# A change to a kernel

A Trainium2 kernel in raw Bass. Each change is traced through the code before it is run; then its result is given, and at the end why.

## The inputs

From the reference program:

~~~python
kernel_name = 'mk_vit_tower_cls_d1_tok_img1024_r4_01a92c'
~~~

The reference program's inputs, by name, type and shape:

~~~text
x: float32 [16, 96, 96, 3]
cls_tok: float32 [1, 1, 256]
L0_tok_W_proj: float32 [256, 768]
L0_tok_b_proj: float32 [256]
L0_tok_pos_emb: float32 [36, 256]
L0_attn_Wq: float32 [256, 256]
L0_attn_Wk: float32 [256, 256]
L0_attn_Wv: float32 [256, 256]
L0_attn_Wo: float32 [256, 256]
L0_attn_bo: float32 [256]
L0_attn_betas: float32 [1, 4, 1, 1]
L0_attn_mem: float32 [4, 64, 64]
L0_attn_z: float32 [4, 64, 1]
L0_ffn_ln_gamma: float32 [256]
L0_ffn_ln_beta: float32 [256]
L0_ffn_router_w: float32 [8, 256]
L0_ffn_w12: float32 [8, 2048, 256]
L0_ffn_w3: float32 [8, 256, 1024]
~~~

## The kernel

This version passes the check below. Parts that the changes do not touch are left out, as marked.

~~~python
from contextlib import ExitStack
import numpy as np
import concourse.bass as bass
from concourse import mybir
F32 = mybir.dt.float32
F32R = mybir.dt.float32r
U32 = mybir.dt.uint32
ALU = mybir.AluOpType
ACT = mybir.ActivationFunctionType
AX_X = mybir.AxisListType.X
P = 128
D = 256
KD = D // P
IMAGES, SIDE, PATCH, CHANNELS = 16, 96, 16, 3
NPATCH = (SIDE // PATCH) ** 2
S = NPATCH + 1
T = IMAGES * S
KE = PATCH * PATCH * CHANNELS // P
IMG_PER_GROUP = P // S
G_ROWS = IMG_PER_GROUP * S
GROUPS = -(-T // G_ROWS)
ROWS = [min(G_ROWS, T - g * G_ROWS) for g in range(GROUPS)]
HEADS, HD = 4, 64
HALF = T // 2
EXPERTS, TOPK = 8, 2
F = 1024
FC = F // P
CAP = -(-T * TOPK * 5 // (4 * EXPERTS))
CW = 192
TAIL = CW - P
PAIRS = EXPERTS // 2
EPS = 1e-5
W12_PARTS = 4
W12_PART = KD * 2 * F // W12_PARTS
FAR = 4096.0
MASKED = -3.0e38
def vit_tower(nc, xT, wpT, pos_bias_cls, wqkvoT, bo, betas, mem_diag, z4, gamma, beta, routerT, w12T, w3T,
              c_sel, c_mask, c_before, c_ident, c_slots, c_token, c_dup, c_head, out):
    with ExitStack() as ctx:
        def sb(name, shape, dt=F32):
            return ctx.enter_context(nc.sbuf_tensor(name, shape, dt))
        def sem(name):
            return ctx.enter_context(nc.semaphore(name))
        bank = [ctx.enter_context(nc.psum_tensor(f"bank{i}", [P, 512], F32)) for i in range(8)]
        ident = sb("ident", [P, P])
# ... lines 46 to 69 left out
        def split_buffers(b):
            return [sb(f"{n}_{b}", [P, size], F32R) for n, size in
                    (("w12_hi", KD * 2 * F), ("w12_lo", KD * 2 * F), ("w3_hi", FC * D), ("w3_lo", FC * D))]
        w_split = [split_buffers(0)]
        dense = ExitStack()
        def sb1(name, shape, dt=F32):
            return dense.enter_context(nc.sbuf_tensor(name, shape, dt))
        sel = sb1("sel", [NPATCH + 2, T])
        pbc = sb1("pbc", [NPATCH + 2, D])
        mask = sb1("mask", [G_ROWS, G_ROWS])
        before = sb1("before", [G_ROWS, G_ROWS])
        ones = sb1("ones", [G_ROWS, G_ROWS])
        x_flat = sb1("x_flat", [P, GROUPS * KE * G_ROWS])
        x_sb = x_flat[:, :].rearrange("p (g k c) -> p g k c", g=GROUPS, k=KE)
        x_taken = [0]
        def in_x_space(rows, a, b, c):
            start = x_taken[0]
            x_taken[0] += a * b * c
            return x_flat[0:rows, start:start + a * b * c].rearrange("p (a b c) -> p a b c", a=a, b=b)
        wp_sb = sb1("wp_sb", [P, KE, D])
# ... lines 90 to 93 left out
        router_sb = sb1("router_sb", [P, KD, EXPERTS])
        mem_bd = sb1("mem_bd", [P, 2, P])
        z_sb = sb1("z_sb", [P, 2, HEADS])
        head_rows = sb1("head_rows", [HEADS, 2, P])
        gate = sb1("gate", [G_ROWS, HEADS])
        keep = sb1("keep", [G_ROWS, HEADS])
        h = sb1("h", [G_ROWS, GROUPS, D])
# ... lines 101 to 104 left out
        kT = sb1("kT", [P, 2, T])
        qneg = sb1("qneg", [P, 2, T])
        sqT = sb1("sqT", [P, 2, T])
        memT = qneg
        den = sb1("den", [G_ROWS, GROUPS, HEADS])
        denT = sb1("denT", [HEADS, T])
        memgate = in_x_space(P, 1, 2, HALF)[:, 0]
        scores = in_x_space(G_ROWS, 2, HEADS, G_ROWS)
        probs = in_x_space(G_ROWS, 2, HEADS, G_ROWS)
        probsT = in_x_space(G_ROWS, 2, HEADS, G_ROWS)
        negmax = sb1("negmax", [G_ROWS, GROUPS, HEADS])
# ... lines 116 to 141 left out
        in_embed = sem("in_embed")
        in_x = [sem(f"in_x{g}") for g in range(GROUPS)]
        in_ident = sem("in_ident")
        in_attn = sem("in_attn")
        in_ffn = sem("in_ffn")
        consts_set = sem("consts_set")
        embed_done = sem("embed_done")
        h_copied = sem("h_copied")
# ... lines 150 to 166 left out
        den_done = sem("den_done")
        denT_in_psum = sem("denT_in_psum")
        denT_done = sem("denT_done")
        mem_in_psum = sem("mem_in_psum")
        memgate_done = sem("memgate_done")
        mem_done = sem("mem_done")
        s_in_psum = sem("s_in_psum")
        masked = sem("masked")
        max_done = sem("max_done")
        exp_done = sem("exp_done")
        pn_done = sem("pn_done")
# ... lines 178 to 221 left out
        def cols(g):
            return slice(g * G_ROWS, g * G_ROWS + ROWS[g])
        WIDE = [(m, n) for m in range(2) for n in range(2)]
        def half(n):
            return slice(n * HALF, (n + 1) * HALF)
        S_BANK = ((0, 1), (2, 3))
        PT_BANK = 4
        PV_BANK, WO_BANK = 5, 6
        ROUTER_BANK = 7
        PLACE_BANK = 3
        block = ctx.enter_context(nc.Block())
        @block.sync
        def _(sp):
# ... lines 235 to 237 left out
            for s in range(2):
                sp.sem_inc(yw_done[s], 1)
            sp.sem_inc(hid_lo_done, 4)
            sp.dma_start(sel[:, :], c_sel).then_inc(in_embed, 16)
            sp.dma_start(pbc[:, :], pos_bias_cls).then_inc(in_embed, 16)
            for g in range(GROUPS):
                sp.dma_start(x_sb[:, g, :, :], xT[g]).then_inc(in_x[g], 16)
            sp.dma_start(mask[:, :], c_mask).then_inc(in_attn, 16)
            sp.dma_start(bo_b[:, :], bo.partition_broadcast(G_ROWS)).then_inc(in_attn, 16)
            sp.dma_start(gate[:, :], betas.partition_broadcast(G_ROWS)).then_inc(in_attn, 16)
            sp.dma_start(z_sb[:, :, :], z4).then_inc(in_attn, 16)
            sp.dma_start(mem_bd[:, :, :], mem_diag).then_inc(in_attn, 16)
            sp.dma_start(head_rows[:, :, :], c_head).then_inc(in_attn, 16)
            for b in range(2):
                sp.dma_start(w12[b][:, :], w12T[b]).then_inc(w12_in[b], 16)
                sp.dma_start(w3[b][:, :], w3T[b]).then_inc(w3_in[b], 16)
                if b == 0:
                    sp.dma_start(gamma_b[:, :], gamma.partition_broadcast(G_ROWS)).then_inc(in_ffn, 16)
# ... lines 256 to 276 left out
        def _(pe):
            E_BANK, T_BANK, V_BANK = (0, 1), (2, 3), (4, 5)
            def embed(g):
                R = ROWS[g]
                if g == 0:
                    pe.wait_ge(in_embed, 48)
                if g >= 2:
                    pe.wait_ge(h_copied, g - 1)
                o = bank[E_BANK[g % 2]][0:R, 0:D]
                pe.matmul(o, sel[:, cols(g)], pbc[:, :], start=True, stop=False)
                pe.wait_ge(in_x[g], 16)
                for k in range(KE):
                    mm = pe.matmul(o, x_sb[:, g, k, 0:R], wp_sb[:, k, :], start=False, stop=(k == KE - 1))
                mm.then_inc(embed_done, 1)
            def turn_hn(g):
                R = ROWS[g]
                if g == 0:
                    pe.wait_ge(in_ident, 16)
                pe.wait_ge(hn_done, g + 1)
                if g >= 2:
                    pe.wait_ge(hnT_done, g - 1)
                for k in range(KD):
                    tr = pe.transpose(bank[T_BANK[g % 2]][:, k * P:k * P + R], hn[0:R, g, k * P:(k + 1) * P], ident[0:R, 0:R])
                tr.then_inc(hnT_in_psum, 1)
            def value(g):
                R = ROWS[g]
# ... lines 303 to 318 left out
            QK_BANK = (0, 1, 6, 7)
# ... lines 320 to 328 left out
            def memory_den():
                pe.wait_ge(v_done, GROUPS)
                for g in range(GROUPS):
                    R = ROWS[g]
                    for m in range(2):
                        if g == 0 or cols(g - 1).stop <= HALF < cols(g).stop:
                            pe.wait_ge(sq_done, (1 if g == 0 else 2) + 2 * m)
                        mm = pe.matmul(bank[4][0:R, g * HEADS:(g + 1) * HEADS], sqT[:, m, cols(g)], z_sb[:, m, :],
                                       start=(m == 0), stop=(m == 1))
                mm.then_inc(den_in_psum, 1)
            def memory_turn():
                pe.wait_ge(den_done, 1)
                for g in range(GROUPS):
                    R = ROWS[g]
                    b, c = g // (GROUPS // 2), g % (GROUPS // 2) * G_ROWS
                    tr = pe.transpose(bank[4 + b][0:HEADS, c:c + R], den[0:R, g, :], ident[0:R, 0:R])
                tr.then_inc(denT_in_psum, 1)
            def memory():
                pe.wait_ge(denT_done, 2)
                for n, (m, hf) in enumerate(WIDE):
                    if n == 0:
                        pe.wait_ge(k_done, 4)
                    if n >= 2:
                        pe.wait_ge(mem_done, n - 1)
                    pe.matmul(bank[4 + n % 2][:, 0:HALF], head_rows[:, m, :], denT[:, half(hf)], start=True, stop=True)
                    pe.matmul(bank[6 + n % 2][:, 0:HALF], mem_bd[:, m, :], sqT[:, m, half(hf)],
                              start=True, stop=True).then_inc(mem_in_psum, 1)
            def score(g):
                R = ROWS[g]
                if g >= 2:
                    pe.wait_ge(masked, 2 * g - 2)
                for hd in range(HEADS):
                    rows = slice(HD * (hd % 2), HD * (hd % 2) + HD)
                    mm = pe.matmul(bank[S_BANK[g % 2][hd % 2]][0:R, (hd // 2) * R:(hd // 2 + 1) * R], qT[rows, hd // 2, cols(g)],
                                   kT[rows, hd // 2, cols(g)], start=True, stop=True)
                mm.then_inc(s_in_psum, 1)
            def turn_probs(g):
                R = ROWS[g]
                pe.wait_ge(pn_done, g + 1)
                if g == 0:
                    pe.wait_ge(mem_done, 4)
                if g >= 1:
                    pe.wait_ge(pT_done, g)
                for hd in range(HEADS):
                    tr = pe.transpose(bank[PT_BANK][0:R, hd * R:(hd + 1) * R], probs[0:R, g % 2, hd, 0:R], ident[0:R, 0:R])
                tr.then_inc(pT_in_psum, 1)
            def attend(g):
                R = ROWS[g]
                pe.wait_ge(pT_done, g + 1)
                if g >= 1:
                    pe.wait_ge(ao_done, g)
                for hd in range(HEADS):
                    rows = slice(HD * (hd % 2), HD * (hd % 2) + HD)
                    mm = pe.matmul(bank[PV_BANK][rows, (hd // 2) * R:(hd // 2 + 1) * R],
                                   v_sb[0:R, g, hd * HD:(hd + 1) * HD], probsT[0:R, g % 2, hd, 0:R], start=True, stop=True)
                mm.then_inc(pv_done, 1)
            def project(g):
                R = ROWS[g]
                pe.wait_ge(ao_done, g + 1)
                if g >= 1:
                    pe.wait_ge(h2_done, g)
                for k in range(2):
                    mm = pe.matmul(bank[WO_BANK][0:R, 0:D], aoT[:, g % 2, k, 0:R], w_sb[:, 3, k, :],
                                   start=(k == 0), stop=(k == 1))
                mm.then_inc(wo_done, 1)
            def turn_xn(g):
                R = ROWS[g]
                pe.wait_ge(xn_done, g + 1)
                if g >= 1:
                    pe.wait_ge(logits_read, g)
                for k in range(KD):
                    tr = pe.transpose(bank[ROUTER_BANK][:, k * P:k * P + R], xn[0:R, g, k * P:(k + 1) * P], ident[0:R, 0:R])
                tr.then_inc(xnT_in_psum, 1)
            def route(g):
                R = ROWS[g]
                pe.wait_ge(xnT_done, g + 1)
                for k in range(KD):
                    mm = pe.matmul(bank[ROUTER_BANK][0:R, 2 * P:2 * P + EXPERTS], xnT[:, g % 2, k, 0:R],
                                   router_sb[:, k, :], start=(k == 0), stop=(k == KD - 1))
                mm.then_inc(logits_in_psum, 1)
            memory_den()
            pe.wait_ge(k_done, 4)
            score(0)
            memory_turn()
            memory()
            for t in range(GROUPS + 6):
                if 5 <= t <= GROUPS + 4:
                    route(t - 5)
                if t + 1 < GROUPS:
                    score(t + 1)
                if 1 <= t <= GROUPS:
                    turn_probs(t - 1)
                if 2 <= t <= GROUPS + 1:
                    attend(t - 2)
                if 3 <= t <= GROUPS + 2:
                    project(t - 3)
                if 4 <= t <= GROUPS + 3:
                    turn_xn(t - 4)
            pe.wait_ge(hot_done, 1)
            for g in range(GROUPS - 1):
                later = GROUPS - 1 - g
# ... lines 430 to 432 left out
            mm = pe.matmul(bank[PLACE_BANK][0:G_ROWS, 0:GROUPS * EXPERTS], before[:, :],
                           hot[:, :, :].rearrange("p g e -> p (g e)"), start=False, stop=True, skip_group_check=True)
            mm.then_inc(count_done, 1)
            def gather(i, b):
                pe.wait_ge(pick_done, 2 * i + b + 1)
                for k in range(KD):
                    for part, x in enumerate((xn_hi, xn_lo)):
                        for g in range(GROUPS):
                            R = ROWS[g]
                            mm = pe.matmul(bank[4 + k][:, part * CW:(part + 1) * CW], x[0:R, g, k * P:(k + 1) * P],
                                           pick[0:R, g, :], start=(g == 0), stop=(g == GROUPS - 1))
                    mm.then_inc(gather_done, 1)
            def slot_info(i, b):
                for s in range(2):
                    o = bank[5][:, 2 * CW + 4 * s:2 * CW + 4 * s + 4]
                    for g in range(GROUPS):
                        R = ROWS[g]
# ... lines 450 to 484 left out
            def expert(i, b, last):
                pe.wait_ge(xb_done, 2 * (2 * i + b) + 2)
                slot_info(i, b)
                gate_up(i, b)
                if not last:
                    gather(i + b, 1 - b)
                down(i, b)
# ... lines 492 to 501 left out
        def _(act):
            act.dma_start(wp_sb[:, :, :], wpT).then_inc(in_embed, 16)
            act.dma_start(ident[:, :], c_ident).then_inc(in_ident, 16)
            act.dma_start(w_sb[:, :, :, :], wqkvoT).then_inc(in_attn, 16)
            def copy_h(g):
                R = ROWS[g]
                act.wait_ge(embed_done, g + 1)
                act.activation(h[0:R, g, :], bank[g % 2][0:R, 0:D], ACT.Copy).then_inc(h_copied, 1)
            def copy_hnT(g):
                R = ROWS[g]
                act.wait_ge(hnT_in_psum, g + 1)
                act.activation(hnT[:, :, cols(g)], bank[2 + g % 2][:, 0:2 * P].rearrange("p (k c) -> p k c", k=KD)[:, :, 0:R],
                               ACT.Copy).then_inc(hnT_done, 1)
            def copy_v(g):
                R = ROWS[g]
                act.wait_ge(v_in_psum, g + 1)
                act.activation(v_sb[0:R, g, :], bank[4 + g % 2][0:R, 0:D], ACT.Copy).then_inc(v_done, 1)
            for t in range(GROUPS + 2):
                if t < GROUPS:
                    copy_h(t)
                if 1 <= t <= GROUPS:
                    copy_hnT(t - 1)
                if t >= 2:
                    copy_v(t - 2)
            act.wait_ge(in_attn, 112)
            act.activation(gate[:, :], gate[:, :], ACT.Exp, scale=-1.0).then_inc(gate_exp, 1)
            QK_BANK = (0, 1, 6, 7)
            for n, (m, hf) in enumerate(WIDE):
# ... lines 530 to 536 left out
            def split_w12(i, b, parts):
                for n in parts:
                    if n == 0:
                        act.wait_ge(w12_in[b], 16 * i + 16)
                    piece = slice(n * W12_PART, (n + 1) * W12_PART)
                    act.activation(w_split[b][0][:, piece], w12[b][:, piece], ACT.Copy).then_inc(w12_hi_done, 1)
            def softmax(t):
                R = ROWS[t]
                act.wait_ge(max_done, t + 1)
                if t >= 2:
                    act.wait_ge(pT_in_psum, t - 1)
                for hd in range(HEADS):
                    a = act.activation(probs[0:R, t % 2, hd, 0:R], scores[0:R, t % 2, hd, 0:R], ACT.Exp,
                                       bias=negmax[0:R, t, hd:hd + 1], accum_out=psums[0:R, t, hd:hd + 1])
                a.then_inc(exp_done, 1)
            def copy_probsT(g):
                R = ROWS[g]
                act.wait_ge(pT_in_psum, g + 1)
                if g >= 2:
                    act.wait_ge(pv_done, g - 1)
                act.activation(probsT[0:R, g % 2, :, 0:R], bank[PT_BANK][0:R, 0:HEADS * R].rearrange("p (h c) -> p h c", h=HEADS),
                               ACT.Copy).then_inc(pT_done, 1)
            def split_xn(g):
                R = ROWS[g]
                act.wait_ge(xn_done, g + 1)
                act.activation(xn_hi[0:R, g, :], xn[0:R, g, :], ACT.Copy).then_inc(xn_hi_done, 1)
            def copy_xnT(g):
                R = ROWS[g]
                act.wait_ge(xnT_in_psum, g + 1)
                if g >= 2:
                    act.wait_ge(logits_in_psum, g - 1)
                act.activation(xnT[:, g % 2, :, 0:R], bank[ROUTER_BANK][:, 0:2 * P].rearrange("p (k c) -> p k c", k=KD)[:, :, 0:R],
                               ACT.Copy).then_inc(xnT_done, 1)
            act.wait_ge(denT_in_psum, 1)
            first = GROUPS // 2 * G_ROWS
            act.activation(denT[:, 0:first], bank[4][0:HEADS, 0:first], ACT.Copy).then_inc(denT_done, 1)
            act.activation(denT[:, first:T], bank[5][0:HEADS, 0:T - first], ACT.Copy).then_inc(denT_done, 1)
            for n in range(len(WIDE)):
                act.wait_ge(mem_in_psum, n + 1)
                if n >= 2:
                    act.wait_ge(mem_done, n - 1)
                act.activation(memgate[:, n % 2, :], bank[4 + n % 2][:, 0:HALF], ACT.Copy).then_inc(memgate_done, 1)
            for t in range(GROUPS + 6):
                if 5 <= t <= GROUPS + 4:
                    copy_xnT(t - 5)
                if t < GROUPS:
                    softmax(t)
                if 1 <= t <= GROUPS:
                    copy_probsT(t - 1)
                if 4 <= t <= GROUPS + 3:
                    split_xn(t - 4)
                if t < W12_PARTS:
                    split_w12(0, 0, (t,))
            act.wait_ge(gap_done, 1)
            act.activation(e1[:, :], gap[:, :], ACT.Exp).then_inc(e1_done, 1)
            def take_tokens(i, b):
                for k in range(KD):
                    act.wait_ge(gather_done, 2 * (2 * i + b) + k + 1)
                    act.activation(xb[:, k, :, :], bank[4 + k][:, 0:2 * CW].rearrange("p (b c) -> p b c", b=2),
                                   ACT.Copy).then_inc(xb_done, 1)
            def expert(i, b, last):
                for fc in range(FC + 1):
# ... lines 599 to 622 left out
        def _(dve):
            steps = [0]
            def then(ins):
                steps[0] += 1
                ins.then_inc(dve_step, 1)
                dve.wait_ge(dve_step, steps[0])
            dve.memset(minus_half[:, :], -0.5).then_inc(consts_set, 1)
            dve.memset(ones[:, :], 1.0)
            dve.memset(logits[:, :, :], 0.0)
            dve.memset(top[:, :, :], 0.0)
            dve.memset(top_i[:, :, :], 0)
            dve.memset(den[:, :, :], 1.0)
            then(dve.memset(info[:, :, :, :].bitcast(F32), 0.0))
            def norm1(g):
                R = ROWS[g]
                dve.wait_ge(rstd1_done, g + 1)
                dve.tensor_scalar(hn[0:R, g, :], h[0:R, g, :], mv1[0:R, g, 0:1], rstd1[0:R, g:g + 1],
                                  ALU.subtract, ALU.mult).then_inc(hn_done, 1)
            for g in range(GROUPS):
                R = ROWS[g]
                dve.wait_ge(h_copied, g + 1)
                then(dve.bn_stats(stats[0:R, g, :], h[0:R, g, :]))
                then(dve.bn_aggr(mv1[0:R, g, :], stats[0:R, g, :]))
                dve.tensor_scalar(var1[0:R, g:g + 1], mv1[0:R, g, 1:2], EPS, None, ALU.add).then_inc(var1_done, 1)
                norm1(g)
            dve.wait_ge(gate_exp, 1)
            then(dve.tensor_scalar(gate[:, :], gate[:, :], 1.0, None, ALU.add))
            then(dve.reciprocal(gate[:, :], gate[:, :]))
            then(dve.tensor_scalar(keep[:, :], gate[:, :], -1.0, 1.0, ALU.mult, ALU.add))
            for n, (m, hf) in enumerate(WIDE):
                dve.wait_ge(q_done, n + 1)
                dve.tensor_scalar(qneg[:, m, half(hf)], qT[:, m, half(hf)], 0.0, None, ALU.min).then_inc(qneg_done, 1)
            for n, (m, hf) in enumerate(WIDE):
                dve.wait_ge(qexp_done, n + 1)
                dve.scalar_tensor_tensor(out=sqT[:, m, half(hf)], in0=qT[:, m, half(hf)], scalar=0.0,
                                         in1=qneg[:, m, half(hf)], op0=ALU.max, op1=ALU.add).then_inc(sq_done, 1)
            def mask_and_max(g):
                R = ROWS[g]
                dve.wait_ge(s_in_psum, g + 1)
                if g >= 2:
                    dve.wait_ge(exp_done, g - 1)
                for hh in range(2):
                    dve.tensor_tensor(scores[0:R, g % 2, hh::2, 0:R],
                                      bank[S_BANK[g % 2][hh]][0:R, 0:2 * R].rearrange("p (h c) -> p h c", h=2),
                                      mask[0:R, 0:R].unsqueeze(1).broadcast_to([R, 2, R]), ALU.add).then_inc(masked, 1)
                dve.wait_ge(masked, 2 * g + 2)
                then(dve.tensor_reduce(negmax[0:R, g, :], scores[0:R, g % 2, :, 0:R], AX_X, ALU.max))
                dve.tensor_scalar(negmax[0:R, g, :], negmax[0:R, g, :], -1.0, None, ALU.mult).then_inc(max_done, 1)
            def memory_den():
                dve.wait_ge(den_in_psum, 1)
                full = (GROUPS - 1) * HEADS
                den2 = den[:, :, :].rearrange("p g h -> p (g h)")
                dve.tensor_scalar(den2[:, 0:full], bank[4][0:G_ROWS, 0:full], 1e-6, None, ALU.add)
                then(dve.tensor_scalar(den2[0:ROWS[-1], full:full + HEADS], bank[4][0:ROWS[-1], full:full + HEADS], 1e-6, None, ALU.add))
                then(dve.reciprocal(den2, den2))
                dve.tensor_tensor(den[:, :, :], den[:, :, :], gate[:, :].unsqueeze(1).broadcast_to([G_ROWS, GROUPS, HEADS]),
                                  ALU.mult).then_inc(den_done, 1)
            def memory_part(n, m, hf):
                dve.wait_ge(memgate_done, n + 1)
                dve.tensor_tensor(memT[:, m, half(hf)], bank[6 + n % 2][:, 0:HALF], memgate[:, n % 2, :], ALU.mult).then_inc(mem_done, 1)
            def normalise(g):
                R = ROWS[g]
                dve.wait_ge(exp_done, g + 1)
                then(dve.reciprocal(psums[0:R, g, :], psums[0:R, g, :]))
                then(dve.tensor_tensor(psums[0:R, g, :], psums[0:R, g, :], keep[0:R, :], ALU.mult))
                dve.tensor_tensor(probs[0:R, g % 2, :, 0:R], probs[0:R, g % 2, :, 0:R],
                                  psums[0:R, g, :].unsqueeze(2).broadcast_to([R, HEADS, R]), ALU.mult).then_inc(pn_done, 1)
            def add_memory(g):
                R = ROWS[g]
                dve.wait_ge(pv_done, g + 1)
                if g == 0:
                    dve.wait_ge(mem_done, 4)
                if g >= 2:
                    dve.wait_ge(wo_done, g - 1)
                dve.tensor_tensor(aoT[:, g % 2, :, 0:R], bank[PV_BANK][:, 0:2 * R].rearrange("p (m c) -> p m c", m=2),
                                  memT[:, :, cols(g)], ALU.add).then_inc(ao_done, 1)
            def residual(g):
                R = ROWS[g]
                dve.wait_ge(wo_done, g + 1)
                dve.wait_ge(h_bo_done, g + 1)
                dve.tensor_tensor(h2[0:R, g, :], bank[WO_BANK][0:R, 0:D], h[0:R, g, :], ALU.add).then_inc(h2_done, 1)
                dve.wait_ge(h2_done, g + 1)
                then(dve.bn_stats(stats[0:R, g, :], h2[0:R, g, :]))
                then(dve.bn_aggr(mv2[0:R, g, :], stats[0:R, g, :]))
                dve.tensor_scalar(var2[0:R, g:g + 1], mv2[0:R, g, 1:2], 1.0 + EPS, EPS * EPS, ALU.mult, ALU.add).then_inc(var2_done, 1)
            def norm2(g):
                R = ROWS[g]
                if g == 0:
                    dve.wait_ge(in_ffn, 128)
                then(dve.scalar_tensor_tensor(out=xg[0:R, g, :], in0=h2[0:R, g, :], scalar=mv2[0:R, g, 0:1],
                                              in1=gamma_b[0:R, :], op0=ALU.subtract, op1=ALU.mult))
                dve.wait_ge(rstd2_done, g + 1)
                dve.scalar_tensor_tensor(out=xn[0:R, g, :], in0=xg[0:R, g, :], scalar=rstd2[0:R, g:g + 1],
                                         in1=beta_b[0:R, :], op0=ALU.mult, op1=ALU.add).then_inc(xn_done, 1)
            def rank(g):
                R = ROWS[g]
                dve.wait_ge(logits_in_psum, g + 1)
                dve.tensor_scalar(logits[0:R, g, :], bank[ROUTER_BANK][0:R, 2 * P:2 * P + EXPERTS], 1e4, -1e4,
                                  ALU.min, ALU.max).then_inc(logits_read, 1)
                dve.wait_ge(logits_read, g + 1)
                then(dve.max(top[0:R, g, :], logits[0:R, g, :]))
                then(dve.max_index(top_i[0:R, g, :], top[0:R, g, :], logits[0:R, g, :]))
            def split_w12(i, b):
                for n in range(W12_PARTS // 2):
                    dve.wait_ge(w12_hi_done, W12_PARTS * (2 * i + b) + n + 1)
                    piece = slice(n * W12_PART, (n + 1) * W12_PART)
                    yield dve.tensor_tensor(w_split[b][1][:, piece], w12[b][:, piece], w_split[b][0][:, piece].bitcast(F32),
                                            ALU.subtract).then_inc(w12_lo_done[0], 1)
            def split_w3(i, b):
                dve.wait_ge(w3_in[b], 16 * i + 16)
                dve.tensor_copy(w_split[b][2][:, :], w3[b][:, :]).then_inc(w3_hi_done, 1)
            def choose(i, b):
                dve.tensor_tensor(pick[:, :, :], slot_iota[:, :].unsqueeze(1).broadcast_to([G_ROWS, GROUPS, CW]),
                                  place[:, bass.ds(2 * i + b, 1), :].rearrange("p o g -> p (o g)").unsqueeze(2).broadcast_to([G_ROWS, GROUPS, CW]),
                                  ALU.is_equal).then_inc(pick_done, 1)
            memory_den()
            mask_and_max(0)
            for n, (m, hf) in enumerate(WIDE):
                memory_part(n, m, hf)
            first_w12 = split_w12(0, 0)
            for t in range(GROUPS + 6):
                if 1 <= t < GROUPS:
                    mask_and_max(t)
                if 5 <= t <= GROUPS + 4:
                    rank(t - 5)
                if 1 <= t <= GROUPS:
                    normalise(t - 1)
                if 2 <= t <= GROUPS + 1:
                    add_memory(t - 2)
                if 3 <= t <= GROUPS + 2:
                    residual(t - 3)
                if 4 <= t <= GROUPS + 3:
                    norm2(t - 4)
                if t in (1, 2):
                    next(first_w12)
                if t == 3:
                    split_w3(0, 0)
            dve.tensor_tensor(gap[:, :], top[:, :, 1], top[:, :, 0], ALU.subtract).then_inc(gap_done, 1)
            then(dve.tensor_copy(top_f[:, :, :], top_i[:, :, :]))
            hots = expert_iota[:, :].unsqueeze(1).broadcast_to([G_ROWS, GROUPS, EXPERTS])
            dve.tensor_tensor(hot0[:, :, :], hots, top_f[:, :, 0:1].broadcast_to([G_ROWS, GROUPS, EXPERTS]), ALU.is_equal)
            then(dve.tensor_tensor(hot1[:, :, :], hots, top_f[:, :, 1:2].broadcast_to([G_ROWS, GROUPS, EXPERTS]), ALU.is_equal))
            R = ROWS[-1]
# ... lines 766 to 831 left out
            expert(PAIRS - 1, 1, True)
        @block.gpsimd
        def _(pool):
            pool.wait_ge(consts_set, 1)
            for g in range(GROUPS):
                R = ROWS[g]
                pool.wait_ge(var1_done, g + 1)
                pool.tensor_tensor(rstd1[0:R, g:g + 1], var1[0:R, g:g + 1], minus_half[0:R, :], ALU.pow).then_inc(rstd1_done, 1)
            pool.wait_ge(in_attn, 112)
            for g in range(GROUPS):
                R = ROWS[g]
                pool.wait_ge(hn_done, g + 1)
                pool.tensor_tensor(h[0:R, g, :], h[0:R, g, :], bo_b[0:R, :], ALU.add).then_inc(h_bo_done, 1)
            def split(i, b):
                for n in range(W12_PARTS // 2, W12_PARTS):
# ... lines 847 to 853 left out
            def split_xn(g):
                R = ROWS[g]
                pool.wait_ge(xn_hi_done, g + 1)
                pool.tensor_tensor(xn_lo[0:R, g, :], xn[0:R, g, :], xn_hi[0:R, g, :].bitcast(F32), ALU.subtract).then_inc(xn_lo_done, 1)
            for t in range(GROUPS + 1):
                if t < GROUPS:
                    R = ROWS[t]
# ... lines 861 to 866 left out
            def scatter(e, s):
                n = 2 * (e % 2) + s
                pool.wait_ge(yw_done[s], e + 2)
                pool.indirect_dma_start(out=out, out_offset=bass.IndirectOffsetOnAxis(ap=slot_token[e % 2][:, s:s + 1], axis=0),
                                        in_=yw[n][:, :], in_offset=None, bounds_check=T - 1, oob_is_err=False,
                                        compute_op=ALU.add).then_inc(scattered[n], 16)
                pool.wait_ge(scattered[n], 16 * (e // 2) + 16)
                pool.sem_inc(yw_free[n], 1)
            pool.wait_ge(h2_stored, 16 * GROUPS)
            for e in range(EXPERTS):
                if e + 1 < EXPERTS:
                    split((e + 1) // 2, (e + 1) % 2)
                for s in range(2):
                    scatter(e, s)
def _constants():
    t = np.arange(T)
    sel = np.zeros((NPATCH + 2, T), np.float32)
    patch = t % S > 0
    sel[t[patch] % S - 1, t[patch]] = 1
    sel[NPATCH, t[patch]] = 1
    sel[NPATCH + 1, t[~patch]] = 1
    q = np.arange(G_ROWS)
    seen = (q[:, None] // S == q[None, :] // S) & (q[:, None] >= q[None, :])
    mask = np.where(seen, 0, MASKED).astype(np.float32)
    before = (q[:, None] < q[None, :]).astype(np.float32)
    slots = np.arange(CW, dtype=np.float32)
    slots[CAP:] = -2 - np.arange(CW - CAP)
    token = np.minimum(q[:, None] + G_ROWS * np.arange(GROUPS)[None, :] + 1, T).astype(np.float32)
    dup = np.zeros((P, 2), np.float32)
    dup[:P - TAIL, 1] = FAR
    head = np.zeros((HEADS, 2, P), np.float32)
    for n in range(HEADS):
        head[n, n // 2, n % 2 * HD:(n % 2 + 1) * HD] = 1
    return [sel, mask, before, np.eye(P, dtype=np.float32), slots, token, dup, head]
def kernel(x, cls_tok, L0_tok_W_proj, L0_tok_b_proj, L0_tok_pos_emb, L0_attn_Wq, L0_attn_Wk, L0_attn_Wv, L0_attn_Wo,
           L0_attn_bo, L0_attn_betas, L0_attn_mem, L0_attn_z, L0_ffn_ln_gamma, L0_ffn_ln_beta, L0_ffn_router_w,
           L0_ffn_w12, L0_ffn_w3):
# ... lines 904 to 906 left out
    def to_partitions(a, k):
        return a.reshape(k, P, -1).transpose(1, 0, 2)
    patches = np.asarray(x).reshape(IMAGES, side, PATCH, side, PATCH, CHANNELS).transpose(0, 1, 3, 2, 4, 5).reshape(IMAGES, NPATCH, -1)
    tokens = np.pad(patches, ((0, 0), (1, 0), (0, 0))).reshape(T, -1)
    tokens = np.pad(tokens, ((0, GROUPS * G_ROWS - T), (0, 0))).reshape(GROUPS, G_ROWS, KE, P)
    mem, z = np.asarray(L0_attn_mem), np.asarray(L0_attn_z)
    mem_diag = np.zeros((P, 2, P), mem.dtype)
    z4 = np.zeros((P, 2, HEADS), z.dtype)
    for n in range(HEADS):
        rows = slice(n % 2 * HD, (n % 2 + 1) * HD)
# ... lines 917 to 919 left out
    arrays = [
        tokens.transpose(0, 3, 2, 1),
        to_partitions(np.asarray(L0_tok_W_proj).T, KE),
        np.concatenate([np.asarray(L0_tok_pos_emb), np.asarray(L0_tok_b_proj)[None], np.asarray(cls_tok)[0]]),
        np.stack([to_partitions(w, KD) for w in weights], axis=1),
        np.asarray(L0_attn_bo), np.asarray(L0_attn_betas).reshape(HEADS), mem_diag, z4,
        np.asarray(L0_ffn_ln_gamma), np.asarray(L0_ffn_ln_beta),
# ... lines 927 to 932 left out
    for n, a in enumerate(arrays):
        a = np.ascontiguousarray(a)
        inputs[f"in{n}"] = a
        args.append(nc.dram_tensor(f"in{n}", a.shape, mybir.dt.from_np(a.dtype), kind="ExternalInput").ap())
    args.append(nc.dram_tensor("out", (T, D), F32, kind="ExternalOutput").ap())
# ... lines 938 to 941 left out
~~~

## The check

Each version is built for the chip and then run in the instruction-level simulator with its race detector on. The run must end, and the outputs must be finite and agree with the reference within bounds. A version can fail by a data race, a semaphore race, a deadlock, NaN or inf, wrong values, a read of memory that it has not written, or a refusal by the build. The simulator fills memory that was never written with NaN and refuses most reads of bytes that still belong to an earlier tile.

## Change 1, to the kernel above

~~~diff
--- before.py
+++ after.py
@@ -4,6 +4,7 @@
 from concourse import mybir
 F32 = mybir.dt.float32
 F32R = mybir.dt.float32r
+BF16 = mybir.dt.bfloat16
 U32 = mybir.dt.uint32
 ALU = mybir.AluOpType
 ACT = mybir.ActivationFunctionType
@@ -34,8 +35,8 @@
 W12_PART = KD * 2 * F // W12_PARTS
 FAR = 4096.0
 MASKED = -3.0e38
-def vit_tower(nc, xT, wpT, pos_bias_cls, wqkvoT, bo, betas, mem_diag, z4, gamma, beta, routerT, w12T, w3T,
-              c_sel, c_mask, c_before, c_ident, c_slots, c_token, c_dup, c_head, out):
+def vit_tower(nc, xT, wpT, pos_cls, bias_rows, wqkvoT, bo, betas, mem_diag, z4, gamma, beta, routerT, w12T, w3T,
+              c_mask, c_before, c_ident, c_slots, c_token, c_dup, c_head, out):
     with ExitStack() as ctx:
         def sb(name, shape, dt=F32):
             return ctx.enter_context(nc.sbuf_tensor(name, shape, dt))
@@ -74,8 +75,10 @@
         dense = ExitStack()
         def sb1(name, shape, dt=F32):
             return dense.enter_context(nc.sbuf_tensor(name, shape, dt))
-        sel = sb1("sel", [NPATCH + 2, T])
-        pbc = sb1("pbc", [NPATCH + 2, D])
+        pos = sb1("pos", [G_ROWS, D])
+        bias = sb1("bias", [G_ROWS, D])
+        ident_bf = sb1("ident_bf", [G_ROWS, G_ROWS], BF16)
+        mask_bf = sb1("mask_bf", [G_ROWS, G_ROWS], BF16)
         mask = sb1("mask", [G_ROWS, G_ROWS])
         before = sb1("before", [G_ROWS, G_ROWS])
         ones = sb1("ones", [G_ROWS, G_ROWS])
@@ -94,7 +97,8 @@
         router_sb = sb1("router_sb", [P, KD, EXPERTS])
         mem_bd = sb1("mem_bd", [P, 2, P])
         z_sb = sb1("z_sb", [P, 2, HEADS])
-        head_rows = sb1("head_rows", [HEADS, 2, P])
+        head_rows = sb1("head_rows", [2 * HEADS, 2, P])
+        head_rows_r = sb1("head_rows_r", [2 * HEADS, 2, P], F32R)
         gate = sb1("gate", [G_ROWS, HEADS])
         keep = sb1("keep", [G_ROWS, HEADS])
         h = sb1("h", [G_ROWS, GROUPS, D])
@@ -107,9 +111,9 @@
         sqT = sb1("sqT", [P, 2, T])
         memT = qneg
         den = sb1("den", [G_ROWS, GROUPS, HEADS])
-        denT = sb1("denT", [HEADS, T])
+        den_split = sb1("den_split", [G_ROWS, GROUPS, 2, HEADS], F32R)
+        denT = sb1("denT", [2 * HEADS, T], F32R)
         memgate = in_x_space(P, 1, 2, HALF)[:, 0]
-        scores = in_x_space(G_ROWS, 2, HEADS, G_ROWS)
         probs = in_x_space(G_ROWS, 2, HEADS, G_ROWS)
         probsT = in_x_space(G_ROWS, 2, HEADS, G_ROWS)
         negmax = sb1("negmax", [G_ROWS, GROUPS, HEADS])
@@ -142,6 +146,8 @@
         in_embed = sem("in_embed")
         in_x = [sem(f"in_x{g}") for g in range(GROUPS)]
         in_ident = sem("in_ident")
+        in_pos = sem("in_pos")
+        pos_done = sem("pos_done")
         in_attn = sem("in_attn")
         in_ffn = sem("in_ffn")
         consts_set = sem("consts_set")
@@ -171,7 +177,7 @@
         memgate_done = sem("memgate_done")
         mem_done = sem("mem_done")
         s_in_psum = sem("s_in_psum")
-        masked = sem("masked")
+        mask_set = sem("mask_set")
         max_done = sem("max_done")
         exp_done = sem("exp_done")
         pn_done = sem("pn_done")
@@ -238,10 +244,11 @@
             for s in range(2):
                 sp.sem_inc(yw_done[s], 1)
             sp.sem_inc(hid_lo_done, 4)
-            sp.dma_start(sel[:, :], c_sel).then_inc(in_embed, 16)
-            sp.dma_start(pbc[:, :], pos_bias_cls).then_inc(in_embed, 16)
             for g in range(GROUPS):
                 sp.dma_start(x_sb[:, g, :, :], xT[g]).then_inc(in_x[g], 16)
+                if g == 0:
+                    sp.dma_start(pos[:, :], pos_cls).then_inc(in_pos, 16)
+                    sp.dma_start(bias[:, :], bias_rows).then_inc(in_pos, 16)
             sp.dma_start(mask[:, :], c_mask).then_inc(in_attn, 16)
             sp.dma_start(bo_b[:, :], bo.partition_broadcast(G_ROWS)).then_inc(in_attn, 16)
             sp.dma_start(gate[:, :], betas.partition_broadcast(G_ROWS)).then_inc(in_attn, 16)
@@ -279,14 +286,13 @@
             def embed(g):
                 R = ROWS[g]
                 if g == 0:
-                    pe.wait_ge(in_embed, 48)
+                    pe.wait_ge(in_embed, 16)
                 if g >= 2:
                     pe.wait_ge(h_copied, g - 1)
                 o = bank[E_BANK[g % 2]][0:R, 0:D]
-                pe.matmul(o, sel[:, cols(g)], pbc[:, :], start=True, stop=False)
                 pe.wait_ge(in_x[g], 16)
                 for k in range(KE):
-                    mm = pe.matmul(o, x_sb[:, g, k, 0:R], wp_sb[:, k, :], start=False, stop=(k == KE - 1))
+                    mm = pe.matmul(o, x_sb[:, g, k, 0:R], wp_sb[:, k, :], start=(k == 0), stop=(k == KE - 1))
                 mm.then_inc(embed_done, 1)
             def turn_hn(g):
                 R = ROWS[g]
@@ -341,7 +347,8 @@
                 for g in range(GROUPS):
                     R = ROWS[g]
                     b, c = g // (GROUPS // 2), g % (GROUPS // 2) * G_ROWS
-                    tr = pe.transpose(bank[4 + b][0:HEADS, c:c + R], den[0:R, g, :], ident[0:R, 0:R])
+                    tr = pe.transpose(bank[4 + b][0:2 * HEADS, c:c + R],
+                                      den_split[0:R, g, :, :].bitcast(F32).rearrange("p s h -> p (s h)"), ident[0:R, 0:R])
                 tr.then_inc(denT_in_psum, 1)
             def memory():
                 pe.wait_ge(denT_done, 2)
@@ -350,17 +357,20 @@
                         pe.wait_ge(k_done, 4)
                     if n >= 2:
                         pe.wait_ge(mem_done, n - 1)
-                    pe.matmul(bank[4 + n % 2][:, 0:HALF], head_rows[:, m, :], denT[:, half(hf)], start=True, stop=True)
+                    pe.matmul(bank[4 + n % 2][:, 0:HALF], head_rows_r[:, m, :], denT[:, half(hf)], start=True, stop=True)
                     pe.matmul(bank[6 + n % 2][:, 0:HALF], mem_bd[:, m, :], sqT[:, m, half(hf)],
                               start=True, stop=True).then_inc(mem_in_psum, 1)
             def score(g):
                 R = ROWS[g]
                 if g >= 2:
-                    pe.wait_ge(masked, 2 * g - 2)
+                    pe.wait_ge(exp_done, g - 1)
+                for hh in range(2):
+                    pe.matmul(bank[S_BANK[g % 2][hh]][0:R, 0:2 * R].rearrange("p (h c) -> p h c", h=2), ident_bf[0:R, 0:R],
+                              mask_bf[0:R, 0:R].unsqueeze(1).broadcast_to([R, 2, R]), start=True, stop=False, skip_group_check=True)
                 for hd in range(HEADS):
                     rows = slice(HD * (hd % 2), HD * (hd % 2) + HD)
                     mm = pe.matmul(bank[S_BANK[g % 2][hd % 2]][0:R, (hd // 2) * R:(hd // 2 + 1) * R], qT[rows, hd // 2, cols(g)],
-                                   kT[rows, hd // 2, cols(g)], start=True, stop=True)
+                                   kT[rows, hd // 2, cols(g)], start=False, stop=True, skip_group_check=True)
                 mm.then_inc(s_in_psum, 1)
             def turn_probs(g):
                 R = ROWS[g]
@@ -408,22 +418,15 @@
                 mm.then_inc(logits_in_psum, 1)
             memory_den()
             pe.wait_ge(k_done, 4)
+            pe.wait_ge(mask_set, 1)
             score(0)
+            score(1)
             memory_turn()
             memory()
-            for t in range(GROUPS + 6):
-                if 5 <= t <= GROUPS + 4:
-                    route(t - 5)
-                if t + 1 < GROUPS:
-                    score(t + 1)
-                if 1 <= t <= GROUPS:
-                    turn_probs(t - 1)
-                if 2 <= t <= GROUPS + 1:
-                    attend(t - 2)
-                if 3 <= t <= GROUPS + 2:
-                    project(t - 3)
-                if 4 <= t <= GROUPS + 3:
-                    turn_xn(t - 4)
+            for t in range(GROUPS + 7):
+                for lag, stage in ((6, route), (0, score), (3, attend), (4, project), (2, turn_probs), (5, turn_xn)):
+                    if 0 <= t - lag < GROUPS and not (stage == score and t < 2):
+                        stage(t - lag)
             pe.wait_ge(hot_done, 1)
             for g in range(GROUPS - 1):
                 later = GROUPS - 1 - g
@@ -503,10 +506,6 @@
             act.dma_start(wp_sb[:, :, :], wpT).then_inc(in_embed, 16)
             act.dma_start(ident[:, :], c_ident).then_inc(in_ident, 16)
             act.dma_start(w_sb[:, :, :, :], wqkvoT).then_inc(in_attn, 16)
-            def copy_h(g):
-                R = ROWS[g]
-                act.wait_ge(embed_done, g + 1)
-                act.activation(h[0:R, g, :], bank[g % 2][0:R, 0:D], ACT.Copy).then_inc(h_copied, 1)
             def copy_hnT(g):
                 R = ROWS[g]
                 act.wait_ge(hnT_in_psum, g + 1)
@@ -517,8 +516,6 @@
                 act.wait_ge(v_in_psum, g + 1)
                 act.activation(v_sb[0:R, g, :], bank[4 + g % 2][0:R, 0:D], ACT.Copy).then_inc(v_done, 1)
             for t in range(GROUPS + 2):
-                if t < GROUPS:
-                    copy_h(t)
                 if 1 <= t <= GROUPS:
                     copy_hnT(t - 1)
                 if t >= 2:
@@ -546,7 +543,7 @@
                 if t >= 2:
                     act.wait_ge(pT_in_psum, t - 1)
                 for hd in range(HEADS):
-                    a = act.activation(probs[0:R, t % 2, hd, 0:R], scores[0:R, t % 2, hd, 0:R], ACT.Exp,
+                    a = act.activation(probs[0:R, t % 2, hd, 0:R], bank[S_BANK[t % 2][hd % 2]][0:R, (hd // 2) * R:(hd // 2 + 1) * R], ACT.Exp,
                                        bias=negmax[0:R, t, hd:hd + 1], accum_out=psums[0:R, t, hd:hd + 1])
                 a.then_inc(exp_done, 1)
             def copy_probsT(g):
@@ -567,25 +564,22 @@
                     act.wait_ge(logits_in_psum, g - 1)
                 act.activation(xnT[:, g % 2, :, 0:R], bank[ROUTER_BANK][:, 0:2 * P].rearrange("p (k c) -> p k c", k=KD)[:, :, 0:R],
                                ACT.Copy).then_inc(xnT_done, 1)
+            softmax(0)
             act.wait_ge(denT_in_psum, 1)
             first = GROUPS // 2 * G_ROWS
-            act.activation(denT[:, 0:first], bank[4][0:HEADS, 0:first], ACT.Copy).then_inc(denT_done, 1)
-            act.activation(denT[:, first:T], bank[5][0:HEADS, 0:T - first], ACT.Copy).then_inc(denT_done, 1)
+            act.activation(denT[:, 0:first], bank[4][0:2 * HEADS, 0:first], ACT.Copy).then_inc(denT_done, 1)
+            act.activation(denT[:, first:T], bank[5][0:2 * HEADS, 0:T - first], ACT.Copy).then_inc(denT_done, 1)
             for n in range(len(WIDE)):
                 act.wait_ge(mem_in_psum, n + 1)
                 if n >= 2:
                     act.wait_ge(mem_done, n - 1)
                 act.activation(memgate[:, n % 2, :], bank[4 + n % 2][:, 0:HALF], ACT.Copy).then_inc(memgate_done, 1)
-            for t in range(GROUPS + 6):
-                if 5 <= t <= GROUPS + 4:
-                    copy_xnT(t - 5)
-                if t < GROUPS:
-                    softmax(t)
-                if 1 <= t <= GROUPS:
-                    copy_probsT(t - 1)
-                if 4 <= t <= GROUPS + 3:
-                    split_xn(t - 4)
-                if t < W12_PARTS:
+            split_w12(0, 0, (0,))
+            for t in range(GROUPS + 7):
+                for lag, stage in ((1, softmax), (6, split_xn), (5, copy_xnT), (2, copy_probsT)):
+                    if 0 <= t - lag < GROUPS and not (stage == softmax and t == 1):
+                        stage(t - lag)
+                if 1 <= t < W12_PARTS:
                     split_w12(0, 0, (t,))
             act.wait_ge(gap_done, 1)
             act.activation(e1[:, :], gap[:, :], ACT.Exp).then_inc(e1_done, 1)
@@ -628,6 +622,8 @@
                 dve.wait_ge(dve_step, steps[0])
             dve.memset(minus_half[:, :], -0.5).then_inc(consts_set, 1)
             dve.memset(ones[:, :], 1.0)
+            dve.wait_ge(in_ident, 16)
+            dve.tensor_copy(ident_bf[:, :], ident[0:G_ROWS, 0:G_ROWS])
             dve.memset(logits[:, :, :], 0.0)
             dve.memset(top[:, :, :], 0.0)
             dve.memset(top_i[:, :, :], 0)
@@ -640,11 +636,18 @@
                                   ALU.subtract, ALU.mult).then_inc(hn_done, 1)
             for g in range(GROUPS):
                 R = ROWS[g]
+                dve.wait_ge(embed_done, g + 1)
+                if g == 0:
+                    dve.wait_ge(pos_done, 1)
+                dve.tensor_tensor(h[0:R, g, :], bank[g % 2][0:R, 0:D], pos[0:R, :], ALU.add).then_inc(h_copied, 1)
                 dve.wait_ge(h_copied, g + 1)
                 then(dve.bn_stats(stats[0:R, g, :], h[0:R, g, :]))
                 then(dve.bn_aggr(mv1[0:R, g, :], stats[0:R, g, :]))
                 dve.tensor_scalar(var1[0:R, g:g + 1], mv1[0:R, g, 1:2], EPS, None, ALU.add).then_inc(var1_done, 1)
                 norm1(g)
+            dve.wait_ge(in_attn, 112)
+            dve.tensor_copy(head_rows_r[:, :, :], head_rows[:, :, :])
+            dve.tensor_copy(mask_bf[:, :], mask[:, :]).then_inc(mask_set, 1)
             dve.wait_ge(gate_exp, 1)
             then(dve.tensor_scalar(gate[:, :], gate[:, :], 1.0, None, ALU.add))
             then(dve.reciprocal(gate[:, :], gate[:, :]))
@@ -656,17 +659,13 @@
                 dve.wait_ge(qexp_done, n + 1)
                 dve.scalar_tensor_tensor(out=sqT[:, m, half(hf)], in0=qT[:, m, half(hf)], scalar=0.0,
                                          in1=qneg[:, m, half(hf)], op0=ALU.max, op1=ALU.add).then_inc(sq_done, 1)
-            def mask_and_max(g):
+            def row_max(g):
                 R = ROWS[g]
                 dve.wait_ge(s_in_psum, g + 1)
-                if g >= 2:
-                    dve.wait_ge(exp_done, g - 1)
                 for hh in range(2):
-                    dve.tensor_tensor(scores[0:R, g % 2, hh::2, 0:R],
-                                      bank[S_BANK[g % 2][hh]][0:R, 0:2 * R].rearrange("p (h c) -> p h c", h=2),
-                                      mask[0:R, 0:R].unsqueeze(1).broadcast_to([R, 2, R]), ALU.add).then_inc(masked, 1)
-                dve.wait_ge(masked, 2 * g + 2)
-                then(dve.tensor_reduce(negmax[0:R, g, :], scores[0:R, g % 2, :, 0:R], AX_X, ALU.max))
+                    max_ins = dve.tensor_reduce(negmax[0:R, g, hh::2], bank[S_BANK[g % 2][hh]][0:R, 0:2 * R].rearrange("p (h c) -> p h c", h=2),
+                                                AX_X, ALU.max)
+                then(max_ins)
                 dve.tensor_scalar(negmax[0:R, g, :], negmax[0:R, g, :], -1.0, None, ALU.mult).then_inc(max_done, 1)
             def memory_den():
                 dve.wait_ge(den_in_psum, 1)
@@ -675,8 +674,10 @@
                 dve.tensor_scalar(den2[:, 0:full], bank[4][0:G_ROWS, 0:full], 1e-6, None, ALU.add)
                 then(dve.tensor_scalar(den2[0:ROWS[-1], full:full + HEADS], bank[4][0:ROWS[-1], full:full + HEADS], 1e-6, None, ALU.add))
                 then(dve.reciprocal(den2, den2))
-                dve.tensor_tensor(den[:, :, :], den[:, :, :], gate[:, :].unsqueeze(1).broadcast_to([G_ROWS, GROUPS, HEADS]),
-                                  ALU.mult).then_inc(den_done, 1)
+                then(dve.tensor_tensor(den[:, :, :], den[:, :, :], gate[:, :].unsqueeze(1).broadcast_to([G_ROWS, GROUPS, HEADS]), ALU.mult))
+                then(dve.tensor_copy(den_split[:, :, 0, :], den[:, :, :]))
+                dve.tensor_tensor(den_split[:, :, 1, :], den[:, :, :], den_split[:, :, 0, :].bitcast(F32),
+                                  ALU.subtract).then_inc(den_done, 1)
             def memory_part(n, m, hf):
                 dve.wait_ge(memgate_done, n + 1)
                 dve.tensor_tensor(memT[:, m, half(hf)], bank[6 + n % 2][:, 0:HALF], memgate[:, n % 2, :], ALU.mult).then_inc(mem_done, 1)
@@ -736,26 +737,18 @@
                                   place[:, bass.ds(2 * i + b, 1), :].rearrange("p o g -> p (o g)").unsqueeze(2).broadcast_to([G_ROWS, GROUPS, CW]),
                                   ALU.is_equal).then_inc(pick_done, 1)
             memory_den()
-            mask_and_max(0)
+            row_max(0)
+            row_max(1)
             for n, (m, hf) in enumerate(WIDE):
                 memory_part(n, m, hf)
             first_w12 = split_w12(0, 0)
-            for t in range(GROUPS + 6):
-                if 1 <= t < GROUPS:
-                    mask_and_max(t)
-                if 5 <= t <= GROUPS + 4:
-                    rank(t - 5)
-                if 1 <= t <= GROUPS:
-                    normalise(t - 1)
-                if 2 <= t <= GROUPS + 1:
-                    add_memory(t - 2)
-                if 3 <= t <= GROUPS + 2:
-                    residual(t - 3)
-                if 4 <= t <= GROUPS + 3:
-                    norm2(t - 4)
-                if t in (1, 2):
+            for t in range(GROUPS + 7):
+                for lag, stage in ((2, normalise), (5, residual), (6, rank), (0, row_max), (5, norm2), (3, add_memory)):
+                    if 0 <= t - lag < GROUPS and not (stage == row_max and t < 2):
+                        stage(t - lag)
+                if t in (2, 3):
                     next(first_w12)
-                if t == 3:
+                if t == 4:
                     split_w3(0, 0)
             dve.tensor_tensor(gap[:, :], top[:, :, 1], top[:, :, 0], ALU.subtract).then_inc(gap_done, 1)
             then(dve.tensor_copy(top_f[:, :, :], top_i[:, :, :]))
@@ -832,6 +825,8 @@
             expert(PAIRS - 1, 1, True)
         @block.gpsimd
         def _(pool):
+            pool.wait_ge(in_pos, 32)
+            pool.tensor_tensor(pos[:, :], pos[:, :], bias[:, :], ALU.add).then_inc(pos_done, 1)
             pool.wait_ge(consts_set, 1)
             for g in range(GROUPS):
                 R = ROWS[g]
@@ -879,12 +874,6 @@
                 for s in range(2):
                     scatter(e, s)
 def _constants():
-    t = np.arange(T)
-    sel = np.zeros((NPATCH + 2, T), np.float32)
-    patch = t % S > 0
-    sel[t[patch] % S - 1, t[patch]] = 1
-    sel[NPATCH, t[patch]] = 1
-    sel[NPATCH + 1, t[~patch]] = 1
     q = np.arange(G_ROWS)
     seen = (q[:, None] // S == q[None, :] // S) & (q[:, None] >= q[None, :])
     mask = np.where(seen, 0, MASKED).astype(np.float32)
@@ -894,10 +883,10 @@
     token = np.minimum(q[:, None] + G_ROWS * np.arange(GROUPS)[None, :] + 1, T).astype(np.float32)
     dup = np.zeros((P, 2), np.float32)
     dup[:P - TAIL, 1] = FAR
-    head = np.zeros((HEADS, 2, P), np.float32)
+    head = np.zeros((2, HEADS, 2, P), np.float32)
     for n in range(HEADS):
-        head[n, n // 2, n % 2 * HD:(n % 2 + 1) * HD] = 1
-    return [sel, mask, before, np.eye(P, dtype=np.float32), slots, token, dup, head]
+        head[:, n, n // 2, n % 2 * HD:(n % 2 + 1) * HD] = 1
+    return [mask, before, np.eye(P, dtype=np.float32), slots, token, dup, head.reshape(2 * HEADS, 2, P)]
 def kernel(x, cls_tok, L0_tok_W_proj, L0_tok_b_proj, L0_tok_pos_emb, L0_attn_Wq, L0_attn_Wk, L0_attn_Wv, L0_attn_Wo,
            L0_attn_bo, L0_attn_betas, L0_attn_mem, L0_attn_z, L0_ffn_ln_gamma, L0_ffn_ln_beta, L0_ffn_router_w,
            L0_ffn_w12, L0_ffn_w3):
@@ -909,6 +898,9 @@
     patches = np.asarray(x).reshape(IMAGES, side, PATCH, side, PATCH, CHANNELS).transpose(0, 1, 3, 2, 4, 5).reshape(IMAGES, NPATCH, -1)
     tokens = np.pad(patches, ((0, 0), (1, 0), (0, 0))).reshape(T, -1)
     tokens = np.pad(tokens, ((0, GROUPS * G_ROWS - T), (0, 0))).reshape(GROUPS, G_ROWS, KE, P)
+    image_rows = np.concatenate([np.asarray(cls_tok)[0], np.asarray(L0_tok_pos_emb)])
+    bias_rows = np.zeros_like(image_rows)
+    bias_rows[1:] = np.asarray(L0_tok_b_proj)
     mem, z = np.asarray(L0_attn_mem), np.asarray(L0_attn_z)
     mem_diag = np.zeros((P, 2, P), mem.dtype)
     z4 = np.zeros((P, 2, HEADS), z.dtype)
@@ -920,7 +912,8 @@
     arrays = [
         tokens.transpose(0, 3, 2, 1),
         to_partitions(np.asarray(L0_tok_W_proj).T, KE),
-        np.concatenate([np.asarray(L0_tok_pos_emb), np.asarray(L0_tok_b_proj)[None], np.asarray(cls_tok)[0]]),
+        np.tile(image_rows, (IMG_PER_GROUP, 1)),
+        np.tile(bias_rows, (IMG_PER_GROUP, 1)),
         np.stack([to_partitions(w, KD) for w in weights], axis=1),
         np.asarray(L0_attn_bo), np.asarray(L0_attn_betas).reshape(HEADS), mem_diag, z4,
         np.asarray(L0_ffn_ln_gamma), np.asarray(L0_ffn_ln_beta),
~~~

### Trace

1. The diff in order.
   - BF16 is added.
   - The signature swaps `pos_bias_cls` and `c_sel` for `pos_cls` and `bias_rows`.
   - SBUF: `sel` and `pbc` go. `pos`, `bias`, `ident_bf`, `mask_bf`, `head_rows_r` and `den_split` come. `head_rows` and `denT` have 8 rows. `scores` goes from x space.
   - Semaphores: `in_pos`, `pos_done` and `mask_set` come. `masked` goes.
   - SP loads `pos` and `bias` after `x` group 0.
   - PE: `embed` starts on k 0. `memory_turn` and `memory` use the hi/lo split. `score` seeds banks 0-3 with the mask. The loop has new lags.
   - ACT: `copy_h` goes, `softmax` reads PSUM, `softmax(0)` is hoisted, the lags change.
   - DVE: makes `h`, the bf16 copies, `row_max`, `den_split`, with new lags. Pool adds `bias` to `pos`. The host arrays follow.

2. Sizes: S=37, T=592, G_ROWS=111, GROUPS=6, ROWS=[111]*5+[37], HALF=296, KE=6.

3. Host arrays. `image_rows` is cls (1 row) plus 36 position rows, so 37; tiled 3 times it is 111 by 256. Each group starts on an image, so the tile fits every group, and `pos[0:37]` fits the last. `bias_rows` is 0 at row 0, as the old `sel` gave cls no bias. Cls patches are zero padding, so their product is 0. The argument order agrees with the signature on the printed lines.

4. Embedding semaphores. `in_embed` now has only `wp_sb`, and the wait is 16. `in_pos` gets two DMAs, 32, and Pool waits for the full 32. DVE waits `pos_done` 1. The matmul k=0 has `start=True`, so stale bits do not matter.

5. Does moving `copy_h` to DVE leave banks 0 and 1 open? `embed(2)` waits `h_copied` 1, which the DVE add out of bank 0 raises. The last reads, g=4 and 5, precede `hn_done` 5 and 6, for which `turn_hn` waits; the Q/K products come after those transposes on PE. Pool changes `h` only after `hn_done` g+1. This is ordered.

6. Startup cycle? DVE waits `embed_done`, then `rstd1_done` from Pool. Pool needs `in_pos`, `consts_set` (raised before any DVE wait) and `var1_done`. `dve.wait_ge(in_ident, 16)` needs one ACT DMA at the head of the queue. No circle appears.

7. Constants. `in_attn` still gets 7 DMAs (six on SP, `w_sb` on ACT), so 112 is met and is the full count. DVE writes `head_rows_r`, then `mask_bf` with `mask_set`. `ident_bf` is followed by waits of `then`. PE waits `mask_set` before `score(0)`. `memory` also stands behind `den_done`, later on DVE than several `then` waits, so `head_rows_r` is finished.

8. Mask seed. `ident_bf.T @ mask_bf` is the mask, K=111, output 2R=222 columns of one bank. The value -3e38 is finite in bf16, and 0 times it is zero. Each bank gets one `start=True`, setting the bits of columns 0:222; head hd then adds at block hd//2 of bank hd%2 without clearing. The Trainium skill's PSUM page says a matmul without `first_mm` adds where the bit is set, so mask plus score results. A second `start` in the bank would have erased bits, but there is none. Operands within each matmul share a dtype.

9. Does a row-tile collision arise? Heads 0 and 2 (partitions 0-63) go to one bank and 1 and 3 (64-127) to the other, so two half-array row tiles never share a bank. The mask matmul spans all row strips, so it is not independent of the head tile that follows it; matmuls complete in program order by the Trainium skill's TensorE page. The skill does not say more about a full-array write followed by a half-array one; a small doubt stays.

10. `row_max`: `[R,2,R]` reduced over X gives `[R,2]` into `negmax[..., hh::2]`, heads hh and hh+2, matching the blocks. Only the second reduce has `then`; the in-place negation reads both. DVE is strict FIFO, and the wait covers the later reduce; `memory_den` has the same pair of writes before one `then`. Each reduce has one PSUM input, legal.

11. Softmax reads bank hd%2, block hd//2, after `max_done`. Overwrite: `score(2)` waits `exp_done` 1, so both DVE and ACT are finished with banks 0 and 1. `score(5)` waits 4, covering softmax 3. Bank 3 as `PLACE_BANK`: DVE's `normalise(5)` waits `exp_done` 6 before `hot_done`. `probs` in x space is first written after `max_done` 1, behind all PE reads of `x_sb`.

12. Denominator. `den` is 1.0 or computed in all rows, so `den_split` is fully written. The hi copy ends before the lo subtraction by `then`. Transposes give 8 rows, order (s h); `head` is reshaped the same way, so hi and lo add. `denT` takes 333 and 259 columns. `denT` and `head_rows_r` are both F32R, written as F32R by ACT and DVE. The loss is near the second-order part, small.

13. Prologue. PE: score 0, score 1, `memory_turn`, `memory`. DVE: `memory_den`, `row_max` 0, `row_max` 1, parts. ACT: softmax 0, `denT`, memgate. Softmax 0 needs `max_done` 1, which needs `s_in_psum` 1 and nothing from `denT`. It proceeds.

14. Loop t=2: PE score(2), `turn_probs(0)` needing `pn_done` 1 from DVE `normalise(0)`, and `mem_done` 4. ACT softmax(1), then `copy_probsT(0)`. t=3: score(3) needs `exp_done` 2; `attend(0)` needs `pT_done` 1; softmax(2) needs `max_done` 3 and `pT_in_psum` 1, all from t=2.

15. Is t=5 a deadlock, where `project(1)` needs `h2_done` 1? DVE does `normalise(3)` (`exp_done` 4, from t=4) then `residual(0)` (`wo_done` 1, PE at t=4), so it is released. `row_max(5)` needs score(5), first in PE's trip. `turn_xn(0)` gets `xn_done` 1 from `norm2(0)`. `add_memory(2)` needs `pv_done` 3 and `wo_done` 1. ACT `copy_xnT(0)` waits `turn_xn(0)`; `turn_probs(3)` before it needs only `pT_done` 3, raised at t=4.

16. t=6: `route(0)` has `xnT_done` 1; `rank(0)` precedes `norm2(1)`; `turn_xn(1)` needs `logits_read` 1 and `xn_done` 2. ACT `split_xn(0)` comes two trips later than before its old place relative to `norm2`. Pool's order of rstd2 and `split_xn` is partly left out. With either order, `norm2(1)` needs at most `xn_hi_done` 1, for which ACT needs only softmax(5) and `xn_done` 1. t=12 has `route(5)`, `split_xn(5)` and `rank(5)`: all stages end.

17. Weight splits: part 0 precedes the loop, parts 1-3 run at t=1..3. DVE takes 1 and 2 at t=2 and 3. No wait is orphaned by `masked` in the printed lines.

18. Space: removed 2368+1024=3392 bytes; added 1024+1024+222+222+1024+192=3708. Growth is 316 bytes; the total cannot be formed. Later buffers may reuse the dense area, and the lines deciding that are left out.

19. Weighing. The riskiest new access is PE reseeding a score bank that DVE and ACT read; `pe.wait_ge(exp_done, g - 1)` closes it, with `max_done` inside softmax. Remaining doubts are the mixed full/half-array writes in a bank and hidden reuse of dense memory. The forecast is a pass.

Verdict before the run: it passes the check (chance of passing: 82 in 100).

### Result

The version failed with a data race.

~~~text
PsumBankConflict: PSUM bank conflict (core 0): PE WRITE(bank3) and the earlier PE WRITE(bank3) both use PSUM bank 3, partitions 0-31, and nothing orders them: the earlier instruction is PE instruction #156 and engine PE is only synchronized with PE instructions through #138. PSUM collision: two Tensor Engine matmuls from different row tiles (stationary operands at SBUF partitions 0 and 64, tiling mode 64x64) write the same PSUM bank quadrant (partitions 0-36 and 0-36) without ordering. The PE array runs different row tiles of one tiling mode concurrently; on trn2 this is NRT error 1004 (PSUM_COLLISION) at 4 or more fp32 columns per matmul and silently wrong sums at 1-2 columns.
Prior Instruction I-370 :  PE Matmult out=[dt.float32@bank3_set:[[512, 37], [1, 74]]] in=[dt.bfloat16@mask_bf_set:[[111, 37], [0, 2], [1, 37]], dt.bfloat16@ident_bf_set:[[111, 37], [1, 37]]] start_tensor_calc=True stop_tensor_calc=False tile_size=(64, 64) tile_position=(0, 0) 
Current Instruction I-372 :  PE Matmult out=[dt.float32@bank3_set:[[512, 37], [1, 37]]] in=[dt.float32@kT_set+76331:[[1184, 64], [1, 37]], dt.float32@qT_set+76331:[[1184, 64], [1, 37]]] start_tensor_calc=False stop_tensor_calc=True tile_size=(64, 64) tile_position=(64, 0) 
  Fil
~~~

## Trying a fix

`ROWS[5]` is 37, so the mask matmul that change 1 adds to `score(5)` contracts over `ident_bf[0:37, 0:37]`. I-370 therefore runs as tile (64, 64) at (0, 0) and writes bank 3. Head 0 (bank 2) comes next, then head 1, I-372: operands at partitions 64-127, tile position (64, 0), again bank 3, partitions 0-36. Queue order does not separate two row tiles of one mode. Groups 0-4 contract over 111 rows and span all row strips; step 9 of the trace took that for every group. The message is cut after "Fil". The repair lets the last mask matmul span every row strip: contract over `G_ROWS`, keep R output columns. A completion wait between seed and head would also serve. Head 3 makes the same pair with the seed in bank 3; no other printed matmul pair shows this slip.

~~~diff
--- before.py
+++ after.py
@@ -366,6 +366,6 @@
                     pe.wait_ge(exp_done, g - 1)
                 for hh in range(2):
-                    pe.matmul(bank[S_BANK[g % 2][hh]][0:R, 0:2 * R].rearrange("p (h c) -> p h c", h=2), ident_bf[0:R, 0:R],
-                              mask_bf[0:R, 0:R].unsqueeze(1).broadcast_to([R, 2, R]), start=True, stop=False, skip_group_check=True)
+                    pe.matmul(bank[S_BANK[g % 2][hh]][0:R, 0:2 * R].rearrange("p (h c) -> p h c", h=2), ident_bf[:, 0:R],
+                              mask_bf[:, 0:R].unsqueeze(1).broadcast_to([G_ROWS, 2, R]), start=True, stop=False, skip_group_check=True)
                 for hd in range(HEADS):
                     rows = slice(HD * (hd % 2), HD * (hd % 2) + HD)
~~~

With K=111 and M=37 the last seed takes all row strips, a different tiling mode from the 64x64 head, as in groups 0-4, which raised no report. Rows 37-110 of `ident_bf[:, 0:37]` are zero and the mask there is finite, so the result is still `mask[0:37, 0:37]`. No count or space changes. Main risk: the stages after `score(5)`, with their new lags, may not have run yet, and a hidden fault there could show. Chance of passing: 86 in 100.

The patched version passed the check.

The pass confirms that contracting over `G_ROWS` cures the fault, and that no later stage held a second fault which this check reports. It tested one hunk, in the simulator, not on a chip. No wait is added and the change stays whole; given up is only that the last seed could share the array with a head in another row tile. The printed lines show no further place to mend.

## Why change 1 failed

The deciding rule is in the Trainium skill's PSUM page: different row tiles of one tiling mode may not write one bank quadrant at once, and software has to keep them apart. Before the change DVE added the mask, so within `score` each bank took the matmuls of one row tile only. A chip would be harmed: the page measured an error from 4 fp32 columns up, and both writes are wider. This kernel on a chip: not run.

The trace in hindsight. Step 9 asked the right question, but carried R=111 over from step 8's "K=111", although step 2 had listed the last group as 37. Putting R=37 into `ident_bf[0:R, 0:R]` would have shown a contraction that fits in 64 rows.

Step 9 also leaned on matmuls completing in program order. The PSUM page carves out different row tiles and leaves their synchronisation to software, so that order did not close the question. The doubt it kept, a full-array write followed by a half-array one, was not the fault: the patched version has that sequence in every group and passes.

Five smaller slips change nothing in the result. Step 6 puts the `ident` DMA at the head of the ACT queue, but `wp_sb` is issued first. Step 15 says `turn_probs(3)` needs only `pT_done` 3, but it also waits for `pn_done` 4, which `normalise(3)` gives in the same trip.

Step 16 puts `route(5)`, `split_xn(5)` and `rank(5)` at t=12, but with lag 6 they run at t=11, and at t=12 no stage runs. It also has `split_xn(0)` two trips later relative to `norm2`: it moved from t=4 to t=6 while `norm2(0)` moved from t=4 to t=5, so the difference is one trip. Step 17 has DVE take parts 1 and 2, but counted from 0, as that step counts them, they are parts 0 and 1.

To carry over. When a matmul is added into a PSUM bank that row-tiled matmuls also write, work out its row tile from the start partition and the contraction size in every group, the short last one above all. If it shares a tiling mode with a different row tile in that bank quadrant, issue order on the Tensor engine does not make it safe.
